# A change to a kernel

A Trainium2 kernel in raw Bass. Each change is traced through the code before it is run; then its result is given, and at the end why.

## The inputs

From the reference program:

~~~python
kernel_name = 'mk_perceiver_d2_seqx_r4_9baca3'
~~~

The reference program's inputs, by name, type and shape:

~~~text
x: float32 [1, 128, 256]
ctx_1024: float32 [1, 12544, 256]
mask_BxSxS2_bf1: bool [1, 128, 12544]
L0_xattn_Wq: float32 [256, 256]
L0_xattn_Wkv: float32 [256, 512]
L0_xattn_Wo: float32 [256, 256]
L0_attn_Wq: float32 [256, 768]
L0_attn_Wk: float32 [256, 768]
L0_attn_Wv: float32 [256, 1536]
L0_attn_Wg: float32 [256, 1536]
L0_attn_Wo: float32 [1536, 256]
L0_attn_conv_q: float32 [768, 4]
L0_attn_conv_k: float32 [768, 4]
L0_attn_conv_v: float32 [1536, 4]
L0_attn_Wgk: float32 [256, 12]
L0_attn_Wb: float32 [256, 12]
L0_attn_b_b: float32 [12]
L0_attn_A_log: float32 [12]
L0_attn_dt_bias: float32 [12]
L0_attn_g_norm_weight: float32 [128]
L0_ffn_router_w: float32 [8, 256]
L0_ffn_router_b: float32 [8]
L0_ffn_expert_w: float32 [8, 256, 256]
L0_ffn_expert_b: float32 [8, 256]
L1_xattn_Wq: float32 [256, 256]
L1_xattn_bq: float32 [256]
L1_xattn_Wk: float32 [256, 256]
L1_xattn_bk: float32 [256]
L1_xattn_Wv: float32 [256, 256]
L1_xattn_bv: float32 [256]
L1_attn_Wqkv: float32 [768, 256]
L1_attn_Wout: float32 [256, 256]
L1_attn_Wgate: float32 [256, 256]
L1_attn_bgate: float32 [256]
L1_attn_decay_param: float32 [16]
L1_ffn_Wg: float32 [256, 8]
L1_ffn_bg: float32 [8]
L1_ffn_We: float32 [8, 256, 256]
L1_ffn_be: float32 [8, 256]
~~~

## The kernel

This version passes the check below. Parts that the changes do not touch are left out, as marked.

~~~python
from contextlib import ExitStack
import concourse.bass as bass
from concourse import mybir
F32 = mybir.dt.float32
BF16 = mybir.dt.bfloat16
U8 = mybir.dt.uint8
ALU = mybir.AluOpType
ACT = mybir.ActivationFunctionType
AX = mybir.AxisListType
P = 128
D = 256
DC = D // P
# ... lines 13 to 40 left out
GH = 4
# ... lines 42 to 44 left out
E = 8
HL, DL = 16, 16
def build(nc, a, out):
# ... lines 48 to 50 left out
    def S(name):
        if name not in sems:
            sems[name] = nc.alloc_semaphore(name)
        return sems[name]
# ... lines 55 to 64 left out
    def nth(name):
        counts[name] = counts.get(name, 0) + 1
        return counts[name]
    def bc(ap, axis, shape):
        return ap.unsqueeze(axis).to_broadcast(shape)
    def wcols(w, c=DC):
        return w.rearrange("(c p) n -> p c n", c=c)
    def sb(st, name, shape, dt=F32):
        return st.enter_context(nc.sbuf_tensor(name, shape, dt))
    def running_maximum(dve, x, c, s, mx, top, run, reads, steps):
        dve.wait_ge(S("smread" + x), reads * (c + 1))
        dve.tensor_reduce(top[:], mx[:], AX.X, ALU.max).then_inc(S("maxstep" + x), 1)
        dve.wait_ge(S("maxstep" + x), steps * c + 1)
        dve.tensor_tensor(run[:, s], run[:, 1 - s], top[:], ALU.max).then_inc(S("maxstep" + x), 1)
        dve.wait_ge(S("maxstep" + x), steps * c + 2)
    with ctx:
        psum = ctx.enter_context(nc.psum_tensor("bank", [P, 8, 512], F32))
        bank = [psum[:, i, :] for i in range(8)]
        bankb = [b.bitcast(BF16) for b in bank]
        keep = ctx.enter_context(ExitStack())
        xres = sb(keep, "xres", [P, D])
        ident = sb(keep, "ident", [P, P])
# ... lines 87 to 93 left out
        stats = sb(keep, "stats", [P, 6])
        mv = sb(keep, "mv", [P, 2])
        rstd = sb(keep, "rstd", [P, 1])
        xn = sb(keep, "xn", [P, D])
        hT = sb(keep, "hT", [P, DC, P])
        def ln_dve(dve, tag):
            dve.bn_stats(stats[:], xres[:]).then_inc(S(tag + "_stats"), 1)
            dve.wait_ge(S(tag + "_stats"), nth(tag + "_stats"))
            dve.bn_aggr(mv[:], stats[:]).then_inc(S(tag + "_var"), 1)
            dve.wait_ge(S(tag + "_var"), nth(tag + "_var"))
            dve.wait_ge(S(tag + "_rstd"), 2)
            dve.tensor_scalar(xn[:], xres[:], mv[:, 0:1], rstd[:, 0:1], ALU.subtract, ALU.mult).then_inc(S(tag + "_xn"), 1)
            dve.wait_ge(S(tag + "_xn"), nth(tag + "_xn"))
        def ln_pool(pool, tag):
            pool.wait_ge(S(tag + "_var"), 1)
            pool.tensor_scalar(rstd[:], mv[:, 1:2], LN_EPS, None, ALU.add).then_inc(S(tag + "_rstd"), 1)
            pool.wait_ge(S(tag + "_rstd"), nth(tag + "_rstd"))
            pool.tensor_tensor(rstd[:], rstd[:], mhalf[:, 0:1], ALU.pow).then_inc(S(tag + "_rstd"), 1)
# ... lines 112 to 117 left out
        def spin(pe, b, n):
            for _ in range(n):
                pe.matmul(bank[b][:, 0:P], ident[:], ident[:], start=True, stop=True)
        def ln_act(act, tag, b):
            act.wait_ge(S(tag + "_xnT"), 1)
            act.copy(hT[:].rearrange("p k t -> p (k t)"), bank[b][:, 0:D]).then_inc(S(tag + "_hT"), 1)
# ... lines 124 to 146 left out
        def load_later_weights(eng, part):
            def get(dst, src):
                eng.dma_start(dst, src).then_inc(S("gw_in"), 16)
# ... lines 150 to 227 left out
        def load_quarters(eng, tile, m, name):
            rows = m.rearrange("(i t) d -> t i d", t=SQ)
            for j in range(P // SQ):
                eng.dma_start(tile[j * SQ:(j + 1) * SQ], rows[:, :, j * QC:(j + 1) * QC]).then_inc(S(name), 16)
# ... lines 232 to 261 left out
        def first_sync(sp):
            sp.dma_start(xres[:], a["x"].rearrange("b q d -> (b q) d")).then_inc(S("x_in"), 16)
# ... lines 264 to 266 left out
        def first_gpsimd(pool):
            pool.memset(mhalf[:], -0.5).then_inc(S("mhalf"), 1)
            pool.wait_ge(S("mhalf"), 1)
            pool.memset(ident[:], 0.0).then_inc(S("ident"), 1)
            pool.wait_ge(S("ident"), nth("ident"))
            pool.affine_select(out=ident[:], in_=ident[:], compare_op=ALU.not_equal, fill=1.0, base=0,
                                          pattern=[[-1, P]], channel_multiplier=1).then_inc(S("ident"), 1)
            pool.wait_ge(S("ident"), nth("ident"))
# ... lines 275 to 289 left out
        def first_tensor(pe):
            pe.wait_ge(S("ident"), 2)
# ... lines 292 to 317 left out
        with nc.Block() as block:
            @block.gpsimd
            def _(pool):
                first_gpsimd(pool)
                pool.tensor_copy(identb[:], ident[:]).then_inc(S("identb"), 1)
# ... lines 323 to 355 left out
                def parts(c, k):
# ... lines 357 to 364 left out
                    pool.tensor_tensor(kh[:, 1, b], f, kh[:, 0, b], ALU.subtract).then_inc(S("k21"), 1)
                    pool.wait_ge(S("k21"), 4 * c + k + 1)
                    pool.tensor_tensor(f, f, kh[:, 0, b], ALU.subtract).then_inc(S("kr1"), 1)
                    pool.wait_ge(S("kr1"), 4 * c + k + 1)
                    pool.tensor_tensor(kh[:, 2, b], f, kh[:, 1, b], ALU.subtract).then_inc(S("k31"), 1)
# ... lines 370 to 420 left out
            def _(pe):
# ... lines 422 to 510 left out
                def step(c, s, n, plan=PE0):
# ... lines 512 to 532 left out
            def _(dve):
                first_vector(dve)
                def side(op, c, s, n):
# ... lines 536 to 562 left out
                    elif op[0] == "M":
# ... lines 564 to 569 left out
                        dve.tensor_tensor(dm0[:, s], run0[:, 1 - s], run0[:, s], ALU.subtract).then_inc(S("dm0"), 1)
                def rescale(c, s):
                    dve.wait_ge(S("acc0"), 4 * c + 1)
                    dve.wait_ge(S("f0"), c + 1)
                    dve.tensor_tensor(acc0[:], acc0[:], bc(f0[:, s, :], 2, [P, H0, D0 + 1]), ALU.mult).then_inc(S("acc0"), 1)
                    for half in range(2):
                        dve.wait_ge(S("acc0"), 4 * c + 2 + half)
                        dve.tensor_tensor(acc0[:, :, D0], acc0[:, :, D0], den0[:, s, :, half],
                                          ALU.add).then_inc(S("acc0"), 1)
                    dve.wait_ge(S("ob0"), c + 1)
                    dve.tensor_tensor(acc0[:, :, 0:D0], acc0[:, :, 0:D0],
                                      bank[OB][:, 0:D].rearrange("p (h d) -> p h d", h=H0),
                                      ALU.add).then_inc(S("acc0"), 1)
                def penalty(c, s, n):
# ... lines 584 to 586 left out
                    dve.tensor_scalar(pen0[:], mask0[:, s], MASKED, -MASKED, ALU.mult,
                                      ALU.add).then_inc(S("pen0"), 1)
# ... lines 589 to 607 left out
                def step(c, s, n):
# ... lines 609 to 619 left out
                def last(c, s, n):
# ... lines 621 to 628 left out
            def _(act):
                first_scalar(act)
                def side(op, c, s, n):
# ... lines 632 to 639 left out
                    elif op[0] == "W":
                        act.wait_ge(S("WT1_psum"), 1)
                        act.copy(WTq[:].rearrange("p k o -> p (k o)"), bank[OB]).then_inc(S("WT1"), 1)
# ... lines 643 to 670 left out
                    elif op[0] == "F":
                        act.wait_ge(S("dm0"), c + 1)
                        act.activation(f0[:, s, :], dm0[:, s, :], ACT.Exp).then_inc(S("f0"), 1)
                def exps(c, s, half, h):
# ... lines 675 to 678 left out
                def take_exps(t):
                    act.wait_ge(S("pt0"), t + 1)
                    act.wait_ge(S("pv0"), CT * (NCH - 1))
                    act.copy(pT0[:, t].rearrange("p h q -> p (h q)"), bank[SX[t % 4]][:]).then_inc(S("pTa0"), 1)
                def read_out(c):
                    act.wait_ge(S("pv0"), CT * (c + 1))
                    act.wait_ge(S("acc0"), 4 * c + 1)
                    act.copy(ots0[:], bank[OT][:, 0:H0 // 2 * P]).then_inc(S("ots0"), 1)
                for op in ACT0[1:5] + ("W0",) + ACT0[5:]:
                    side(op, 0, 0, 0)
                def step(c, s, n):
# ... lines 690 to 697 left out
                def last(c, s, n):
# ... lines 699 to 748 left out
        def b4(i):
            return bank[i][:].rearrange("p (h t) -> p h t", h=GH)
# ... lines 751 to 755 left out
        with nc.Block() as block:
# ... lines 757 to 764 left out
            def _(pool):
# ... lines 766 to 770 left out
                def add_taps(g):
# ... lines 772 to 774 left out
                    pool.tensor_tensor(c, t[3], t[2], ALU.add).then_inc(S("tapsum"), 1)
                    pool.wait_ge(S("tapsum"), nth("tapsum"))
                    pool.tensor_tensor(c, c, t[1], ALU.add).then_inc(S("tapsum"), 1)
                    pool.wait_ge(S("tapsum"), nth("tapsum"))
                    pool.tensor_tensor(c, c, t[0], ALU.add).then_inc(S("convp"), 1)
# ... lines 780 to 786 left out
                pool.tensor_tensor(DT[:], Ec[:], bc(tri[:], 1, [P, NH, P]), ALU.mult).then_inc(S("DT"), 1)
# ... lines 788 to 792 left out
                pool.tensor_tensor(sg[:], sg[:], bc(gnw[:], 1, [P, NH, DV]), ALU.mult).then_inc(S("sgw"), 1)
# ... lines 794 to 797 left out
            def _(dve):
# ... lines 799 to 802 left out
                dve.reciprocal(rd0[:], rd0[:]).then_inc(S("o0step"), 1)
# ... lines 804 to 807 left out
                dve.tensor_tensor(o3, acc0[:, :, 0:D0], bc(rd0[:], 2, [P, H0, D0]), ALU.mult).then_inc(S("o0"), 1)
                dve.wait_ge(S("o0"), nth("o0"))
                dve.wait_ge(S("x1_psum"), 1)
                dve.tensor_tensor(xres[:], xres[:], bank[6][:, 0:D], ALU.add).then_inc(S("x1"), 1)
# ... lines 812 to 814 left out
                dve.tensor_tensor(gz[:], bank[7][:, 0:2 * NH], gbias[:], ALU.add).then_inc(S("gstep"), 1)
# ... lines 816 to 825 left out
                dve.tensor_scalar(ge[:], ge[:], 1.0, None, ALU.add).then_inc(S("ge1"), 1)
                dve.wait_ge(S("ge1"), nth("ge1"))
                dve.reciprocal(beta[:], ge[:, NH:]).then_inc(S("beta"), 1)
                dve.wait_ge(S("beta"), nth("beta"))
                dve.wait_ge(S("softplus"), 1)
                dve.tensor_tensor(gp[:], gp[:], ge[:, 0:NH], ALU.add).then_inc(S("gstep"), 1)
# ... lines 832 to 835 left out
                dve.tensor_tensor(R[:], bc(tri[:], 1, [P, NH, P]), bc(gk[:], 2, [P, NH, P]), ALU.mult).then_inc(S("R"), 1)
# ... lines 837 to 852 left out
                dve.tensor_scalar(nk[:], bank[ZB[0]][:, 0:NH], 1e-6, None, ALU.add).then_inc(S("nk"), 1)
                dve.wait_ge(S("nk"), 1)
                dve.reciprocal(ck[:], nk[:]).then_inc(S("ck"), 1)
                dve.wait_ge(S("ck"), 1)
                dve.tensor_tensor(ck[:], ck[:], beta[:], ALU.mult).then_inc(S("ck"), 1)
                for g in range(NG):
# ... lines 859 to 862 left out
                    dve.tensor_tensor(U[:, hb(g)], AT[:, hb(g)], bc(level[:, 0], 1, [P, GH, P]), ALU.mult).then_inc(S("Ustep"), 1)
                    dve.wait_ge(S("Ustep"), g + 1)
                    dve.tensor_tensor(U[:, hb(g)], U[:, hb(g)], bc(ident[:], 1, [P, GH, P]), ALU.add).then_inc(S("U1"), 1)
                    dve.wait_ge(S("U1"), g + 1)
                    dve.transpose(X[:, hb(g)], U[:, hb(g)]).then_inc(S("X1"), 1)
                def values_rows(g):
                    dve.wait_ge(S("vT"), g + 1)
                    dve.tensor_tensor(vt[:, hb(g)], b4(SIDE[g]), bc(rk[:, hb(g)], 2, [P, GH, P]), ALU.mult).then_inc(S("vt"), 1)
# ... lines 871 to 873 left out
                for n in range(1, NL + 1):
                    for g in range(NG):
# ... lines 876 to 879 left out
                        dve.tensor_tensor(Z[:, hb(g)], b4(ZB[g]), bc(level[:, n], 1, [P, GH, P]), ALU.mult).then_inc(S("Z"), 1)
                    if n == NL:
                        query_rows(2)
                    for g in range(NG):
                        dve.wait_ge(S("XZ"), NG * (n - 1) + g + 1)
                        if n < NL:
                            if n == 1:
                                dve.wait_ge(S("X1"), g + 1)
                            dve.tensor_tensor(X[:, hb(g)], X[:, hb(g)], b4(XB[g]), ALU.subtract).then_inc(S("X"), 1)
                        else:
                            dve.wait_ge(S("U"), NG * (NL - 2) + g + 1)
                            dve.tensor_tensor(U[:, hb(g)], U[:, hb(g)], b4(XB[g]), ALU.subtract).then_inc(S("U5"), 1)
                    if n == 3:
                        dve.wait_ge(S("n2q"), 1)
                        dve.tensor_scalar(tq[:], bank[SIDE[0]][:, 0:NH], 1e-6, DV * LN_EPS * DK, ALU.add, ALU.mult).then_inc(S("tq"), 1)
# ... lines 895 to 901 left out
                for g in range(NG):
                    dve.wait_ge(S("dmm"), g + 1)
                    dve.wait_ge(S("w"), g + 1)
                    dve.tensor_tensor(w[HALF:, hb(g)], w[HALF:, hb(g)], b4(ZB[g])[HALF:], ALU.subtract).then_inc(S("dl"), 1)
                dve.wait_ge(S("sgw"), 1)
                dve.wait_ge(S("tq"), 1)
                def normalised(g):
                    dve.wait_ge(S("og"), g + 1)
                    dve.wait_ge(S("rms"), g + 1)
                    dve.tensor_tensor(oh[:, hb(g)], oh[:, hb(g)], bc(ss[:, hb(g)], 2, [P, GH, DV]), ALU.mult).then_inc(S("on"), 1)
                for g in range(NG):
                    dve.wait_ge(S("osq"), g + 1)
                    dve.tensor_reduce(ss[:, hb(g)], Z[:, hb(g)], AX.X, ALU.add).then_inc(S("ss"), 1)
                    dve.wait_ge(S("ss"), 2 * g + 1)
                    dve.tensor_tensor(ss[:, hb(g)], ss[:, hb(g)], tq[:, hb(g)], ALU.add).then_inc(S("ss"), 1)
                    dve.tensor_tensor(oh[:, hb(g)], b4(XB[g]), sg[:, hb(g)], ALU.mult).then_inc(S("og"), 1)
# ... lines 918 to 921 left out
                dve.tensor_tensor(xres[:], xres[:], bank[SIDE[0]][:, 0:D], ALU.add).then_inc(S("x2"), 1)
                dve.wait_ge(S("x2"), nth("x2"))
            @block.scalar
            def _(act):
# ... lines 926 to 933 left out
                def keep_rows(g):
                    b0, n = GROUPS[g]
                    act.wait_ge(S("cproj"), g + 1)
                    act.copy(xpad[:, b0:b0 + n, TAPS - 1:], b4(GBANK[g])[:, 0:n]).then_inc(S("qcopy"), 1)
# ... lines 938 to 952 left out
                def gate(g):
                    act.wait_ge(S("gproj"), g + 1)
                    act.activation(sg[:, hb(g)], b4(SIDE[g]), ACT.Silu).then_inc(S("sg"), 1)
# ... lines 956 to 966 left out
                act.copy(oT0[:].rearrange("p k t -> p (k t)"), bank[7][:, 0:D]).then_inc(S("o0T"), 1)
# ... lines 968 to 971 left out
                act.activation(nA[:], nA[:], ACT.Exp).then_inc(S("nA"), 1)
                act.wait_ge(S("ge_in"), 1)
                act.activation(ge[:], ge[:], ACT.Exp).then_inc(S("ge"), 1)
# ... lines 975 to 986 left out
                for g in range(NG):
                    act.wait_ge(S("dsum"), g + 1)
                    act.activation(Ek[:, hb(g)], b4(DB[g]), ACT.Exp).then_inc(S("Ek"), 1)
# ... lines 990 to 1020 left out
                for g in range(NG):
                    act.wait_ge(S("wmm"), g + 1)
                    act.copy(w[:, hb(g)], b4(XB[g])).then_inc(S("w"), 1)
                for g in range(NG):
                    act.wait_ge(S("zmm"), g + 1)
                    act.copy(Z[HALF:, hb(g)], b4(ZB[g])[HALF:]).then_inc(S("z"), 1)
                for g in range(NG):
                    act.wait_ge(S("omm"), g + 1)
                    act.activation(Z[:, hb(g)], b4(XB[g]), ACT.Square).then_inc(S("osq"), 1)
                def expert(i):
                    act.wait_ge(S("e0T_psum"), i + 1)
                    act.copy(eT0[:, :, i, :], bank[EBANK[i]][:].rearrange("p (k o) -> p k o", k=DC)).then_inc(S("e0T"), 1)
                for i in range(4):
                    expert(i)
                for g in range(NG):
                    act.wait_ge(S("oT_psum"), g + 1)
                    act.copy(oT[:, hb(g)], b4(ZB[g])).then_inc(S("oT"), 1)
# ... lines 1038 to 1043 left out
            def _(pe):
                def heads(g, b, lhs, rhs, name, transpose=False):
                    for j in range(GH):
                        h = g * GH + j
                        o = bank[b][:, j * P:(j + 1) * P]
                        ins = pe.transpose(o, lhs(h), ident[:]) if transpose else \
                            pe.matmul(o, lhs(h), rhs(h), start=True, stop=True)
                    ins.then_inc(S(name), 1)
                def project(g):
                    b0, n = GROUPS[g]
                    for j in range(n):
                        b = b0 + j
                        for k in range(DC):
                            ins = pe.matmul(bank[GBANK[g]][:, j * P:(j + 1) * P], Wc[:, k, b * P:(b + 1) * P], hT[:, k, :],
                                            start=(k == 0), stop=(k == DC - 1))
                    ins.then_inc(S("cproj"), 1)
                def gate(g):
                    for k in range(DC):
                        ins = pe.matmul(bank[SIDE[g]][:], hT[:, k, :], Wg[:, k, g * 512:(g + 1) * 512],
# ... lines 1063 to 1091 left out
                spin(pe, 4, 2)
                pe.wait_ge(S("o0"), 1)
                for k in range(DC):
                    ins = pe.transpose(bank[7][:, k * P:(k + 1) * P], o0[:, k * P:(k + 1) * P], ident[:])
# ... lines 1096 to 1104 left out
                spin(pe, 3, 2)
                pe.wait_ge(S("ln1_hT"), 1)
                pe.wait_ge(S("gw_in"), 16 * GW_LOADS)
                for k in range(DC):
                    ins = pe.matmul(bank[7][:, 0:2 * NH], hT[:, k, :], Wgb[:, k, :], start=(k == 0), stop=(k == DC - 1))
# ... lines 1110 to 1122 left out
                spin(pe, 2, 5)
# ... lines 1124 to 1132 left out
                for n in range(1, NL + 1):
                    for g in range(NG):
# ... lines 1135 to 1144 left out
                        heads(g, ZB[g], lambda h: AT[:, h], lambda h: X[:, h], "Zmm")
# ... lines 1146 to 1152 left out
                    for g in range(NG):
# ... lines 1154 to 1156 left out
                        if n < NL:
                            heads(g, XB[g], lambda h: U[:, h], lambda h: Z[:, h], "XZ")
                        else:
                            heads(g, XB[g], lambda h: Z[:, h], lambda h: U[:, h], "XZ")
# ... lines 1161 to 1171 left out
                for g in range(NG):
# ... lines 1173 to 1177 left out
                    heads(g, SIDE[g], lambda h: cv[:, 2 * KB + h], None, "vT", True)
                for g in range(NG):
                    pe.wait_ge(S("U5"), g + 1)
                    pe.wait_ge(S("vt"), g + 1)
                    heads(g, XB[g], lambda h: U[:, h], lambda h: vt[:, h], "wmm")
# ... lines 1183 to 1196 left out
                for g in range(NG):
                    pe.wait_ge(S("dl"), g + 1)
                    heads(g, XB[g], lambda h: at[:, h], lambda h: w[:, h], "omm")
                def expert(i):
                    if i in (2, 3, 7):
                        pe.wait_ge(S("e0T"), EFREED[i])
                    if EBANK[i] in XB and i < 7:
                        pe.wait_ge(S("og"), XB.index(EBANK[i]) + 1)
                    for k in range(DC):
                        for c in range(DC):
                            ins = pe.transpose(bank[EBANK[i]][:, (k * DC + c) * P:(k * DC + c + 1) * P],
                                               ew[:, i * DC + c, k * P:(k + 1) * P], ident[:])
                    ins.then_inc(S("e0T_psum"), 1)
                pe.wait_ge(S("ew0_in"), 16)
                for i in range(4):
                    expert(i)
                for g in range(NG):
                    pe.wait_ge(S("on"), g + 1)
                    heads(g, ZB[g], lambda h: oh[:, h], None, "oT_psum", True)
                    if g == 0:
                        expert(4)
                        expert(5)
                    if g:
                        into_rows(g - 1)
                into_rows(NG - 1)
                expert(6)
                expert(7)
# ... lines 1224 to 1230 stand in the diff
            rw = sb(mo, "rw" + tag, [E, D])
            rb = sb(mo, "rb" + tag, [P, E])
            eb = sb(mo, "eb" + tag, [E, D])
            order = sb(mo, "order" + tag, [P, E])
            lg = sb(mo, "lg" + tag, [P, E])
            lx = sb(mo, "lx" + tag, [P, E])
            best = sb(mo, "best" + tag, [P, 1])
            pick = sb(mo, "pick" + tag, [P, E])
            eq = sb(mo, "eq" + tag, [P, E])
            chosen = sb(mo, "chosen" + tag, [P, E])
# ... lines 1241 to 1246 stand in the diff
                if last:
                    pe.wait_ge(S(n("eT")), 2 * g + 2)
# ... lines 1249 to 1254 stand in the diff
                if router_rows:
                    sp.dma_start(rw[:], router).then_inc(S(n("rw_in")), 16)
                else:
                    sp.dma_start(rwT[:], wcols(router)).then_inc(S(n("rw_in")), 16)
                sp.dma_start(rb[:], router_bias.partition_broadcast(P)).then_inc(S(n("rb_in")), 16)
                sp.dma_start(eb[:], expert_bias).then_inc(S(n("eb_in")), 16)
                if loads:
                    loads(sp)
                if last:
                    sp.wait_ge(S(n("x")), 1)
                    sp.dma_start(out.rearrange("b q d -> (b q) d"), xres[:]).then_inc(S("out"), 16)
                    sp.wait_ge(S("out"), 16)
            def mixture_gpsimd(pool):
                for e in range(E):
                    pool.memset(order[:, e:e + 1], float(E - e)).then_inc(S(n("order")), 1)
                ln_pool(pool, n("ln"))
                if clears:
                    clears(pool)
            def mixture_tensor(pe):
                if last:
                    pe.wait_ge(S(n("eT")), 5)
                spin(pe, 3 if last else 7, 6 if last else 3)
                ln_pe(pe, n("ln"), 0)
                spin(pe, 3 if last else 7, 2)
                pe.wait_ge(S(n("rw_in")), 16)
                if router_rows:
                    for k in range(DC):
                        ins = pe.transpose(bank[1][:, k * E:(k + 1) * E], rw[:, k * P:(k + 1) * P], ident[0:E, 0:E])
                    ins.then_inc(S(n("rwT_psum")), 1)
                    pe.wait_ge(S(n("rwT")), 1)
                pe.wait_ge(S(n("ln_hT")), 1)
                if last:
                    pe.wait_ge(S(n("eT")), E)
# ... lines 1288 to 1300 stand in the diff
                    act.copy(rwT[:].rearrange("p k e -> p (k e)"), bank[1][:, 0:DC * E]).then_inc(S(n("rwT")), 1)
                ln_act(act, n("ln"), 0)
                act.wait_ge(S(n("shifted")), 1)
                act.activation(ex[:], lx[:], ACT.Exp).then_inc(S(n("ex")), 1)
# ... lines 1305 to 1314 stand in the diff
                dve.tensor_scalar(lx[:], lg[:], best[:, 0:1], None, ALU.subtract).then_inc(S(n("shifted")), 1)
                dve.wait_ge(S(n("shifted")), nth(n("shifted")))
                dve.wait_ge(S(n("order")), E)
                for r in range(top):
                    if r:
                        dve.scalar_tensor_tensor(out=lg[:], in0=pick[:], scalar=LOWEST, in1=lg[:], op0=ALU.mult,
                                                     op1=ALU.add).then_inc(S(n("step")), 1)
                        dve.wait_ge(S(n("step")), nth(n("step")))
                        dve.tensor_reduce(best[:], lg[:], AX.X, ALU.max).then_inc(S(n("step")), 1)
                        dve.wait_ge(S(n("step")), nth(n("step")))
                    dve.tensor_scalar(eq[:], lg[:], best[:, 0:1], None, ALU.is_ge).then_inc(S(n("step")), 1)
                    dve.wait_ge(S(n("step")), nth(n("step")))
                    dve.tensor_tensor(eq[:], eq[:], order[:], ALU.mult).then_inc(S(n("step")), 1)
                    dve.wait_ge(S(n("step")), nth(n("step")))
                    dve.tensor_reduce(best[:], eq[:], AX.X, ALU.max).then_inc(S(n("step")), 1)
                    dve.wait_ge(S(n("step")), nth(n("step")))
                    dve.tensor_scalar(pick[:], eq[:], best[:, 0:1], None, ALU.is_ge).then_inc(S(n("step")), 1)
                    dve.wait_ge(S(n("step")), nth(n("step")))
                    if r:
                        dve.tensor_tensor(chosen[:], chosen[:], pick[:], ALU.add).then_inc(S(n("step")), 1)
                        dve.wait_ge(S(n("step")), nth(n("step")))
                    else:
                        dve.tensor_copy(chosen[:], pick[:]).then_inc(S(n("step")), 1)
                        dve.wait_ge(S(n("step")), nth(n("step")))
                dve.wait_ge(S(n("ex")), 1)
                dve.tensor_tensor(wt[:], ex[:], chosen[:], ALU.mult).then_inc(S(n("step")), 1)
                dve.wait_ge(S(n("step")), nth(n("step")))
                dve.tensor_reduce(total[:], ex[:] if top == 1 else wt[:], AX.X, ALU.add).then_inc(S(n("step")), 1)
                dve.wait_ge(S(n("step")), nth(n("step")))
# ... lines 1344 to 1358 stand in the diff
        QAT = DC * 10 * P
        OAT = QAT + H1 * P
        lT = home[:, 0:QAT].rearrange("p (k b o) -> p k b o", k=DC, b=10)
        qrows = home[0:KONES, QAT:OAT].bitcast(BF16).rearrange("r (s h q) -> r s h q", s=2, h=H1)
        ots1 = home[:, OAT:OAT + GH * P]
        o1 = home[:, OAT + GH * P:OAT + GH * P + D]
        blk16 = home[:, OAT + GH * P + D:OAT + GH * P + D + P]
        qf = home[:, OAT + GH * P + D + P:OAT + GH * P + 2 * D + P].rearrange("p (b q) -> p b q", b=DC)
        q3 = home[:, OAT + GH * P + 2 * D + P:OAT + GH * P + 2 * D + P + 3 * DC * P // 2].bitcast(BF16).rearrange(
            "p (t b q) -> p t b q", t=3, b=DC)
        dec = sb(lw, "dec", [P, DC])
        bg = sb(lw, "bg", [P, DC])
        xb = ExitStack()
        acc1 = sb(xb, "acc1", [P, H1, D1 + 1])
        bv1 = sb(xb, "bv1", [P, D])
        rd1 = sb(xb, "rd1", [P, H1])
        l1 = ExitStack()
        R1, PR = 3, 8
        krows = [sb(l1, f"krows{half}", [KONES, R1, H1, HW[half]], BF16) for half in range(2)]
        v1 = sb(l1, "v1", [P, R1, CT, VW])
# ... lines 1379 to 1390 left out
        GPARTS = 4
        def gather(sp, c, half):
            for part in range(GPARTS):
                heads = slice(part * H1 // GPARTS, (part + 1) * H1 // GPARTS)
                sp.dma_start(krows[half][0:KROWS, c % R1, heads].rearrange("r h m -> r (h m)"),
                             kscr[half][c].rearrange("j (d h) b m -> (j d) (h b) m", d=D1)[:, heads].rearrange("r h m -> r (h m)")
# ... lines 1397 to 1401 left out
        def l1_loads(sp):
# ... lines 1403 to 1406 left out
            for c in range(DC):
                sp.dma_start(dec[:, c:c + 1], dp[c].unsqueeze(1).to_broadcast([HL // DC, DL]).unsqueeze(2)
# ... lines 1409 to 1433 left out
        moe0 = experts("moe0", a["L0_ffn_router_w"], True, a["L0_ffn_router_b"], a["L0_ffn_expert_b"], 1, False,
# ... lines 1435 to 1469 left out
        def second_sync(sp):
# ... lines 1471 to 1475 left out
            def late_weights(sp, part):
                if part == 0:
# ... lines 1478 to 1514 left out
        def second_gpsimd(pool):
            def maximum(c):
# ... lines 1517 to 1523 left out
                pool.tensor_tensor(neg1[:], neg1[:], n31[:, 0, 0:H1], ALU.subtract).then_inc(S("maxstep1"), 1)
# ... lines 1525 to 1527 left out
                pool.tensor_tensor(n31[:, 2, 0:H1], neg1[:], n31[:, 1, 0:H1], ALU.subtract).then_inc(S("n31"), 1)
                if some(c - 1):
                    pool.wait_ge(S("f1"), c - 1)
                pool.tensor_tensor(dm1[:, s], run1[:, 1 - s], run1[:, s], ALU.subtract).then_inc(S("dm1"), 1)
            def rescale(c):
                pool.wait_ge(S("acc1"), 2 * c + 1)
                pool.wait_ge(S("f1"), c + 1)
                pool.tensor_tensor(acc1[:], acc1[:], bc(f1[:, c % 2, :], 2, [P, H1, D1 + 1]), ALU.mult).then_inc(S("acc1"), 1)
            def block_mask():
                pool.memset(blk16[:], 1.0).then_inc(S("blk16"), 1)
                pool.wait_ge(S("blk16"), nth("blk16"))
                v = blk16[:].rearrange("p (b u) -> p b u", u=DL)
                pool.affine_select(out=v, in_=v, compare_op=ALU.is_ge, fill=0.0, base=0,
                                              pattern=[[-DL, P // DL], [0, DL]], channel_multiplier=1).then_inc(S("blk16"), 1)
                pool.wait_ge(S("blk16"), nth("blk16"))
                pool.affine_select(out=v, in_=v, compare_op=ALU.is_ge, fill=0.0, base=DL - 1,
                                              pattern=[[DL, P // DL], [0, DL]], channel_multiplier=-1).then_inc(S("blk16"), 1)
# ... lines 1545 to 1561 left out
        def second_tensor(pe):
# ... lines 1563 to 1636 left out
            for b in range(DC):
                for i in range(DC):
                    ins = pe.matmul(bank[5][:, b * P:(b + 1) * P], WTq[:, i, b * P:(b + 1) * P],
                                    hT[:, i, :], start=(i == 0), stop=(i == DC - 1))
            ins.then_inc(S("q1_psum"), 1)
            pe.wait_ge(S("lraw_in"), 48)
            for i, b in enumerate(LB):
                for k in range(DC):
                    for c in range(2):
                        ins = pe.transpose(bank[b][:, (k * 2 + c) * P:(k * 2 + c + 1) * P],
                                           lraw[:, 2 * i + c, k * P:(k + 1) * P], ident[:])
# ... lines 1648 to 1659 left out
            def pick_rows(i):
                pe.wait_ge(S("lT"), (0, 0, 1, 2)[i])
# ... lines 1662 to 1670 left out
            pe.wait_ge(S("lT"), len(LB))
            for n, op in enumerate(PRO1):
# ... lines 1673 to 1682 left out
                elif n > len(PRO1) - 5:
                    spin(pe, 6, 2)
# ... lines 1685 to 1702 left out
        def second_vector(dve):
            def query():
                dve.wait_ge(S("q1_psum"), 1)
                for b in range(DC):
                    dve.tensor_scalar(qf[:, b], bank[5][:, b * P:(b + 1) * P], b1[:, 0, b:b + 1], S1,
                                                ALU.add, ALU.mult).then_inc(S("qf"), 1)
# ... lines 1709 to 1711 left out
                dve.tensor_tensor(qf[:], qf[:], q3[:, 0], ALU.subtract).then_inc(S("qf"), 1)
# ... lines 1713 to 1715 left out
                dve.tensor_tensor(q3[:, 2], qf[:], q3[:, 1], ALU.subtract).then_inc(S("q3"), 1)
# ... lines 1717 to 1734 left out
            def add_values(c):
                dve.wait_ge(S("acc1"), 2 * c + 2)
                dve.wait_ge(S("ob1"), c + 1)
                dve.tensor_tensor(acc1[:], acc1[:],
                                  bank[sm_bank(("R", c, 0))].rearrange("p (h d) -> p h d", h=H1)[:, :, 0:D1 + 1],
                                  ALU.add).then_inc(S("acc1"), 1)
# ... lines 1741 to 1747 left out
            ln_dve(dve, "ln2")
            dve.wait_ge(S("bv1_in"), 16)
            dve.tensor_tensor(xres[:], xres[:], bv1[:], ALU.add).then_inc(S("x3"), 1)
# ... lines 1751 to 1763 left out
        def second_scalar(act):
            def rows_of_maximum(c):
                act.wait_ge(S("mt1"), c + 1)
                act.copy(n3T1[:, c % 2, :], bankb[sm_bank(("M", c, 0))][0:3 * HP, 0:P]).then_inc(S("n3T1"), 1)
                act.wait_ge(S("dm1"), c + 1)
                act.activation(f1[:, c % 2, :], dm1[:, c % 2, :], ACT.Exp).then_inc(S("f1"), 1)
            def softmax(c, u):
# ... lines 1771 to 1774 left out
                act.activation(p1[:, g % PR, :], bank[ST1[g % 3]][:], ACT.Exp).then_inc(S("exp1"), 1)
            ln_act(act, "ln2", 4)
            for i, b in enumerate(LB):
                act.wait_ge(S("lT_psum"), i + 1)
                act.copy(lT[:, :, 2 * i:2 * i + 2, :], bank[b][:].rearrange("p (k c o) -> p k c o", k=DC, c=2)
                         ).then_inc(S("lT"), 1)
            for i in range(NPICK):
                act.wait_ge(S("qpick_psum"), i + 1)
                act.copy(qrows[0:KROWS, 0].rearrange("r (b l) q -> r l b q", b=DC)[:, 2 * i:2 * i + 2],
                         bank[PBANK[i]][0:KROWS].rearrange("r (l b q) -> r l b q", l=2, b=DC)).then_inc(S("qpicked"), 1)
            def take_late(i):
# ... lines 1786 to 1788 left out
                act.copy(v1late[:, i, 0:H1 * (D1 + 1)].rearrange("p (h d) -> p h d", h=H1)[:, :, 0:D1],
# ... lines 1790 to 1793 left out
            act.activation(dec[:], dec[:], ACT.Exp, scale=-1.0).then_inc(S("edec"), 1)
# ... lines 1795 to 1798 left out
                softmax(0, u)
            for c in range(NCH):
                for t in range(CT):
                    for k in range(SLOTS):
                        if k < 2:
                            for u in (4 * t + 2 * k + 4, 4 * t + 2 * k + 5):
                                if u < UNITS:
                                    softmax(c, u)
                                elif c + 1 < NCH:
                                    softmax(c + 1, u - UNITS)
                        for kind, d, h in plan1(c, t, k):
                            if kind == "M":
                                rows_of_maximum(d)
        moe0[0].close()
        l1.close()
        la = ExitStack()
        eT1 = sb(la, "eT1", [P, DC, E, D])
        qkv = sb(la, "qkv", [P, 6, P])
        ng = sb(la, "ng", [P, 4, P])
# ... lines 1818 to 1830 stand in the diff
            dve.wait_ge(S("lstep"), nth("lstep"))
            o3 = o1[:].rearrange("p (h d) -> p h d", h=H1)
            dve.tensor_tensor(o3, acc1[:, :, 0:D1], bc(rd1[:], 2, [P, H1, D1]), ALU.mult).then_inc(S("lstep"), 1)
            dve.wait_ge(S("lstep"), nth("lstep"))
            dve.tensor_tensor(xres[:], xres[:], o1[:], ALU.add).then_inc(S("lstep"), 1)
            dve.wait_ge(S("lstep"), nth("lstep"))
            ln_dve(dve, "ln3")
            dve.wait_ge(S("edec"), 1)
            dve.tensor_scalar(dec[:], dec[:], 1.0, None, ALU.add).then_inc(S("decstep"), 1)
            dve.wait_ge(S("decstep"), nth("decstep"))
            dve.reciprocal(dec[:], dec[:]).then_inc(S("decstep"), 1)
# ... lines 1842 to 1892 stand in the diff
            expert(2)
            act.wait_ge(S("gate_psum"), 1)
            for c in range(DC):
                act.activation(gl[:, c], bank[6][:, c * P:(c + 1) * P], ACT.Sigmoid,
                               bias=bg[:, c:c + 1]).then_inc(S("gate"), 1)
# ... lines 1898 to 1903 stand in the diff
                for k in range(DC):
                    for c in range(DC):
# ... lines 1906 to 1947 stand in the diff
                moe0[1](sp)
                second_sync(sp)
                sp.wait_ge(S("ln3_xn"), 1)
                moe1[1](sp)
            @block.gpsimd
            def _(pool):
                moe0[2](pool)
                second_gpsimd(pool)
                linear_gpsimd(pool)
                moe1[2](pool)
            @block.tensor
            def _(pe):
                moe0[3](pe)
                second_tensor(pe)
                linear_tensor(pe)
                moe1[3](pe)
            @block.scalar
            def _(act):
                moe0[4](act)
                second_scalar(act)
                linear_scalar(act)
                moe1[4](act)
            @block.vector
            def _(dve):
# ... lines 1972 to 1974 left out
                moe1[5](dve)
        moe1[0].close()
        la.close()
# ... lines 1978 to 1996 left out
~~~

## The check

Each version is built for the chip and then run in the instruction-level simulator with its race detector on. The run must end, and the outputs must be finite and agree with the reference within bounds. A version can fail by a data race, a semaphore race, a deadlock, NaN or inf, wrong values, a read of memory that it has not written, or a refusal by the build. The simulator fills memory that was never written with NaN and refuses most reads of bytes that still belong to an earlier tile.

## Change 1, to the kernel above

~~~diff
--- before.py
+++ after.py
@@ -1224,7 +1224,7 @@
         gd.close()
         xa.close()
         gw.close()
-        def experts(tag, router, router_rows, router_bias, expert_bias, top, last, loads=None, clears=None, turned=None):
+        def experts(tag, router, router_rows, router_bias, expert_bias, top, last, loads=None, clears=None, turned=None, x=xres):
             mo = ExitStack()
             eT = turned
             rwT = sb(mo, "rwT" + tag, [P, DC, E])
@@ -1241,6 +1241,7 @@
             ex = sb(mo, "ex" + tag, [P, E])
             total = sb(mo, "total" + tag, [P, 1])
             wt = sb(mo, "wt" + tag, [P, E])
+            wr = sb(mo, "wr" + tag, [P, E])
             wtT = rw[:, 0:P]
             n = lambda name: tag + name
             def product(pe, g):
@@ -1249,6 +1250,11 @@
                 b = (5, 6, 7, 0)[g]
                 for k in range(DC):
                     ins = pe.matmul(bank[b][:], hT[:, k, :], eT[:, k, 2 * g:2 * g + 2].rearrange("p e o -> p (e o)"),
+                                    start=(k == 0), stop=(k == DC - 1))
+                ins.then_inc(S(n("y")), 1)
+            def single_product(pe, e):
+                for k in range(DC):
+                    ins = pe.matmul(bank[0][:, e % 2 * D:(e % 2 + 1) * D], hT[:, k, :], eT[:, k, e, :],
                                     start=(k == 0), stop=(k == DC - 1))
                 ins.then_inc(S(n("y")), 1)
             def mixture_sync(sp):
@@ -1288,13 +1294,15 @@
                 for k in range(DC):
                     ins = pe.matmul(bank[2][:, 0:E], hT[:, k, :], rwT[:, k, :], start=(k == 0), stop=(k == DC - 1))
                 ins.then_inc(S(n("logits_psum")), 1)
-                for g in range(E // 2):
+                for g in range(E // 2 - 1):
                     product(pe, g)
                 pe.wait_ge(S(n("wt")), 1)
                 pe.transpose(bank[1][0:E, 0:P], wt[:], ident[:]).then_inc(S(n("wtT_psum")), 1)
+                single_product(pe, E - 2)
                 pe.wait_ge(S(n("wtT")), 1)
                 pe.wait_ge(S(n("eb_in")), 16)
                 pe.matmul(bank[2][:, 0:D], wtT[:], eb[:], start=True, stop=True).then_inc(S(n("bias_psum")), 1)
+                single_product(pe, E - 1)
             def mixture_scalar(act):
                 if router_rows:
                     act.wait_ge(S(n("rwT_psum")), 1)
@@ -1305,10 +1313,18 @@
                 act.wait_ge(S(n("wtT_psum")), 1)
                 act.copy(wtT[:], bank[1][0:E, 0:P]).then_inc(S(n("wtT")), 1)
             def mixture_vector(dve):
-                ln_dve(dve, n("ln"))
+                dve.bn_stats(stats[:], x[:]).then_inc(S(n("ln_stats")), 1)
+                dve.wait_ge(S(n("ln_stats")), 1)
+                dve.bn_aggr(mv[:], stats[:]).then_inc(S(n("ln_var")), 1)
+                dve.wait_ge(S(n("ln_var")), 1)
+                dve.tensor_scalar(xn[:], x[:], mv[:, 0:1], None, ALU.subtract).then_inc(S(n("ln_xn")), 1)
+                if x is not xres:
+                    dve.tensor_copy(xres[:], x[:]).then_inc(S(n("x_copy")), 1)
                 dve.wait_ge(S(n("rb_in")), 16)
+                dve.wait_ge(S(n("ln_rstd")), 2)
                 dve.wait_ge(S(n("logits_psum")), 1)
-                dve.tensor_tensor(lg[:], bank[2][:, 0:E], rb[:], ALU.add).then_inc(S(n("step")), 1)
+                dve.scalar_tensor_tensor(out=lg[:], in0=bank[2][:, 0:E], scalar=rstd[:, 0:1], in1=rb[:], op0=ALU.mult,
+                                         op1=ALU.add).then_inc(S(n("step")), 1)
                 dve.wait_ge(S(n("step")), nth(n("step")))
                 dve.tensor_reduce(best[:], lg[:], AX.X, ALU.max).then_inc(S(n("step")), 1)
                 dve.wait_ge(S(n("step")), nth(n("step")))
@@ -1344,15 +1360,23 @@
                 dve.reciprocal(total[:], total[:]).then_inc(S(n("step")), 1)
                 dve.wait_ge(S(n("step")), nth(n("step")))
                 dve.tensor_scalar(wt[:], wt[:], total[:, 0:1], None, ALU.mult).then_inc(S(n("wt")), 1)
-                dve.wait_ge(S(n("wt")), nth(n("wt")))
+                dve.wait_ge(S(n("wt")), 1)
+                dve.tensor_scalar(wr[:], wt[:], rstd[:, 0:1], None, ALU.mult).then_inc(S(n("wr")), 1)
+                dve.wait_ge(S(n("wr")), 1)
+                if x is not xres:
+                    dve.wait_ge(S(n("x_copy")), 1)
                 for e in range(E):
-                    dve.wait_ge(S(n("y")), e // 2 + 1)
+                    if e == E - 1:
+                        dve.wait_ge(S(n("bias_psum")), 1)
+                        dve.tensor_tensor(xres[:], xres[:], bank[2][:, 0:D], ALU.add).then_inc(S(n("step")), 1)
+                        dve.wait_ge(S(n("step")), nth(n("step")))
+                    dve.wait_ge(S(n("y")), e // 2 + 1 + e // (E - 1))
                     dve.scalar_tensor_tensor(out=xres[:], in0=bank[(5, 6, 7, 0)[e // 2]][:, (e % 2) * D:(e % 2 + 1) * D],
-                                                 scalar=wt[:, e:e + 1], in1=xres[:], op0=ALU.mult, op1=ALU.add).then_inc(S(n("step")), 1)
-                    dve.wait_ge(S(n("step")), nth(n("step")))
-                dve.wait_ge(S(n("bias_psum")), 1)
-                dve.tensor_tensor(xres[:], xres[:], bank[2][:, 0:D], ALU.add).then_inc(S(n("x")), 1)
-                dve.wait_ge(S(n("x")), nth(n("x")))
+                                                 scalar=wr[:, e:e + 1], in1=xres[:], op0=ALU.mult, op1=ALU.add
+                                                 ).then_inc(S(n("step" if e < E - 1 else "x")), 1)
+                    if e < E - 1:
+                        dve.wait_ge(S(n("step")), nth(n("step")))
+                dve.wait_ge(S(n("x")), 1)
             return mo, mixture_sync, mixture_gpsimd, mixture_tensor, mixture_scalar, mixture_vector
         lw = ExitStack()
         lraw = sb(lw, "lraw", [P, 10, D])
@@ -1818,13 +1842,15 @@
         kvp = sb(la, "kvp", [P, DC, P])
         scan = sb(la, "scan", [P, 4, P])
         qs = sb(la, "qs", [P, DC, P])
-        rden = sb(la, "rden", [P, DC, P])
+        den = sb(la, "den", [P, HL])
         ol = sb(la, "ol", [P, DC, P])
         gl = sb(la, "gl", [P, DC, P])
         spare = sb(la, "spare", [P, 1])
         EB = (0, 1, 2, 7)
         def linear_gpsimd(pool):
             ln_pool(pool, "ln3")
+        def two_blocks(i):
+            return bank[i][:, 0:D].rearrange("p (c t) -> p c t", c=DC)
         def linear_vector(dve):
             dve.wait_ge(S("acc1"), 2 * NCH + 1)
             dve.reciprocal(rd1[:], acc1[:, :, D1]).then_inc(S("lstep"), 1)
@@ -1842,51 +1868,57 @@
             dve.wait_ge(S("decstep"), nth("decstep"))
             dve.tensor_scalar(dec[:], dec[:], 1e-8, None, ALU.max).then_inc(S("dec"), 1)
             dve.wait_ge(S("dec"), 1)
-            q4 = qkv[:, 0:4]
+            q, k, v = (qkv[:, DC * i:DC * i + DC] for i in range(3))
+            eq, ek = ng[:, 0:DC], ng[:, DC:2 * DC]
             dve.wait_ge(S("qkv_psum"), 1)
-            dve.tensor_scalar(ng[:], b4(3), 0.0, None, ALU.min).then_inc(S("ng"), 1)
-            dve.wait_ge(S("eng"), 1)
-            dve.scalar_tensor_tensor(out=q4, in0=b4(3), scalar=0.0, in1=ng[:], op0=ALU.max,
-                                     op1=ALU.add).then_inc(S("phi"), 1)
-            dve.wait_ge(S("phi"), 1)
+            dve.tensor_scalar(gl[:], two_blocks(3), 0.0, None, ALU.max).then_inc(S("pos"), 1)
+            dve.wait_ge(S("pos"), nth("pos"))
+            dve.wait_ge(S("exps"), 1)
+            dve.scalar_tensor_tensor(out=k, in0=ek, scalar=1.0, in1=gl[:], op0=ALU.min, op1=ALU.add).then_inc(S("phi"), 1)
+            dve.wait_ge(S("phi"), nth("phi"))
             for c in range(DC):
                 d = dec[:, c:c + 1].to_broadcast([P, P])
-                dve.tensor_tensor_scan(scan[:, 2 + c], d, qkv[:, 2 + c], 0.0, ALU.mult, ALU.add).then_inc(S("lstep"), 1)
-                dve.wait_ge(S("lstep"), nth("lstep"))
-                dve.tensor_tensor(qs[:, c], qkv[:, c], scan[:, 2 + c], ALU.mult).then_inc(S("qs"), 1)
+                dve.tensor_tensor_scan(scan[:, 2 + c], d, k[:, c], 0.0, ALU.mult, ALU.add).then_inc(S("kscan"), 1)
+            dve.wait_ge(S("qkv_psum"), 2)
+            dve.tensor_scalar(ol[:], two_blocks(4), 0.0, None, ALU.max).then_inc(S("pos"), 1)
+            dve.wait_ge(S("pos"), nth("pos"))
+            dve.wait_ge(S("exps"), 2)
+            dve.scalar_tensor_tensor(out=q, in0=eq, scalar=1.0, in1=ol[:], op0=ALU.min, op1=ALU.add).then_inc(S("phi"), 1)
+            dve.wait_ge(S("phi"), nth("phi"))
+            dve.wait_ge(S("kscan"), DC)
+            dve.tensor_tensor(qs[:], q, scan[:, 2:4], ALU.mult).then_inc(S("qs"), 1)
             dve.wait_ge(S("vl"), 1)
-            dve.tensor_tensor(kvp[:], qkv[:, 2:4], qkv[:, 4:6], ALU.mult).then_inc(S("lstep"), 1)
+            dve.tensor_tensor(kvp[:], k, v, ALU.mult).then_inc(S("lstep"), 1)
             dve.wait_ge(S("lstep"), nth("lstep"))
             for c in range(DC):
                 d = dec[:, c:c + 1].to_broadcast([P, P])
-                dve.tensor_tensor_scan(scan[:, c], d, kvp[:, c], 0.0, ALU.mult, ALU.add).then_inc(S("lstep"), 1)
-                dve.wait_ge(S("lstep"), nth("lstep"))
-            dve.tensor_tensor(ol[:], qkv[:, 0:2], scan[:, 0:2], ALU.mult).then_inc(S("lstep"), 1)
+                dve.tensor_tensor_scan(scan[:, c], d, kvp[:, c], 0.0, ALU.mult, ALU.add).then_inc(S("vscan"), 1)
             dve.wait_ge(S("den_psum"), 1)
-            dve.tensor_scalar(rden[:], bank[5][:, 0:D].rearrange("p (c t) -> p c t", c=DC), 1e-6, None, ALU.max).then_inc(S("lstep"), 1)
-            dve.wait_ge(S("lstep"), nth("lstep") + 1)
-            dve.reciprocal(rden[:], rden[:]).then_inc(S("rden"), 1)
-            dve.wait_ge(S("rden"), nth("rden"))
-            dve.tensor_tensor(ol[:], ol[:], rden[:], ALU.mult).then_inc(S("ol"), 1)
-            dve.wait_ge(S("ol"), nth("ol"))
-            dve.tensor_tensor(kvp[:], ol[:], qkv[:, 4:6], ALU.subtract).then_inc(S("mixstep"), 1)
+            dve.tensor_scalar(den[:], bank[5][:, D:D + HL], 1e-6, None, ALU.max).then_inc(S("lstep"), 1)
+            dve.wait_ge(S("lstep"), nth("lstep"))
+            dve.reciprocal(den[:], den[:]).then_inc(S("rden"), 1)
+            dve.wait_ge(S("vscan"), DC)
+            dve.tensor_tensor(ol[:], q, scan[:, 0:2], ALU.mult).then_inc(S("lstep"), 1)
+            dve.wait_ge(S("lstep"), nth("lstep"))
+            dve.wait_ge(S("rden_psum"), 1)
+            dve.tensor_tensor(ol[:], ol[:], two_blocks(3), ALU.mult).then_inc(S("ol"), 1)
+            dve.wait_ge(S("ol"), 1)
+            dve.tensor_tensor(kvp[:], ol[:], v, ALU.subtract).then_inc(S("mixstep"), 1)
             dve.wait_ge(S("mixstep"), nth("mixstep"))
             dve.wait_ge(S("gate"), DC)
-            dve.tensor_tensor(kvp[:], kvp[:], gl[:], ALU.mult).then_inc(S("mixstep"), 1)
-            dve.wait_ge(S("mixstep"), nth("mixstep"))
-            dve.tensor_tensor(kvp[:], kvp[:], qkv[:, 4:6], ALU.add).then_inc(S("mixed"), 1)
+            dve.tensor_tensor(kvp[:], kvp[:], gl[:], ALU.mult).then_inc(S("mixed"), 1)
             dve.wait_ge(S("x5_psum"), 1)
-            dve.tensor_tensor(xres[:], xres[:], bank[5][:, 0:D], ALU.add).then_inc(S("x5"), 1)
-            dve.wait_ge(S("x5"), nth("x5"))
         def linear_scalar(act):
             def expert(i):
                 act.wait_ge(S("moe1eT_psum"), i + 1)
                 act.copy(eT1[:, :, i, :], bank[EB[i % 4]][:].rearrange("p (k o) -> p k o", k=DC)).then_inc(S("moe1eT"), 1)
             ln_act(act, "ln3", 0)
-            act.wait_ge(S("ng"), 1)
-            act.activation(ng[:], ng[:], ACT.Exp).then_inc(S("eng"), 1)
+            act.wait_ge(S("qkv_psum"), 1)
+            act.activation(ng[:, DC:2 * DC], two_blocks(3), ACT.Exp).then_inc(S("exps"), 1)
             act.wait_ge(S("qkv_psum"), 2)
-            act.copy(qkv[:, 4:6], bank[4][:, 0:D].rearrange("p (c t) -> p c t", c=2)).then_inc(S("vl"), 1)
+            act.activation(ng[:, 0:DC], two_blocks(4), ACT.Exp).then_inc(S("exps"), 1)
+            act.wait_ge(S("qkv_psum"), 3)
+            act.copy(qkv[:, 2 * DC:3 * DC], two_blocks(5)).then_inc(S("vl"), 1)
             expert(0)
             expert(1)
             act.activation(spare[:], bg[:, 0:1], ACT.Sigmoid)
@@ -1898,6 +1930,8 @@
             for i in range(3, E):
                 expert(i)
         def linear_tensor(pe):
+            def wout(k):
+                return lT[:, k, 6:8, :].rearrange("p c o -> p (c o)")
             def expert(i):
                 if i >= 4:
                     pe.wait_ge(S("moe1eT"), i - 3)
@@ -1906,42 +1940,52 @@
                         ins = pe.transpose(bank[EB[i % 4]][:, (k * DC + c) * P:(k * DC + c + 1) * P],
                                            ew[:, i * DC + c, k * P:(k + 1) * P], ident[:])
                 ins.then_inc(S("moe1eT_psum"), 1)
-            spin(pe, 6, 9)
+            spin(pe, 6, 17)
             ln_pe(pe, "ln3", 0)
             spin(pe, 6, 2)
             pe.wait_ge(S("ln3_hT"), 1)
-            for b in range(6):
-                o = bank[3][:, b * P:(b + 1) * P] if b < 4 else bank[4][:, (b - 4) * P:(b - 3) * P]
-                for k in range(DC):
-                    ins = pe.matmul(o, lT[:, k, b, :], hT[:, k, :], start=(k == 0), stop=(k == DC - 1))
-                if b in (3, 5):
-                    ins.then_inc(S("qkv_psum"), 1)
+            for i, part in ((3, 1), (4, 0), (5, 2)):
+                for c in range(DC):
+                    for k in range(DC):
+                        ins = pe.matmul(bank[i][:, c * P:(c + 1) * P], lT[:, k, DC * part + c, :], hT[:, k, :],
+                                        start=(k == 0), stop=(k == DC - 1))
+                ins.then_inc(S("qkv_psum"), 1)
             pe.wait_ge(S("moe1ew_in"), 16)
             expert(0)
             expert(1)
-            spin(pe, 6, 7)
-            pe.wait_ge(S("qs"), DC)
-            pe.matmul(bank[5][:, 0:D], blk16[:], qs[:].rearrange("p c t -> p (c t)"), start=True,
-                      stop=True).then_inc(S("den_psum"), 1)
+            spin(pe, 6, 5)
+            pe.wait_ge(S("qs"), 1)
+            for c in range(DC):
+                ins = pe.matmul(bank[5][:, D + c * (HL // DC):D + (c + 1) * (HL // DC)], qs[:, c, :],
+                                blk16[:].rearrange("p (h d) -> p h d", d=DL)[:, :, 0], start=True, stop=True)
+            ins.then_inc(S("den_psum"), 1)
+            pe.wait_ge(S("vl"), 1)
+            pe.matmul(bank[4][:, 0:D], ident[:], xres[:], start=True, stop=False)
+            for k in range(DC):
+                pe.matmul(bank[4][:, 0:D], qkv[:, 2 * DC + k, :], wout(k), start=False, stop=False)
+            pe.wait_ge(S("rden"), 1)
+            for c in range(DC):
+                heads = den[:, c * (HL // DC):(c + 1) * (HL // DC)]
+                ins = pe.transpose(bank[3][:, c * P:(c + 1) * P], bc(heads, 2, [P, HL // DC, DL]).rearrange("p h d -> p (h d)"), ident[:])
+            ins.then_inc(S("rden_psum"), 1)
             expert(2)
-            expert(3)
-            spin(pe, 6, 10)
+            spin(pe, 6, 3)
             pe.wait_ge(S("ol"), 1)
             for b in range(DC):
                 for k in range(DC):
                     ins = pe.matmul(bank[6][:, b * P:(b + 1) * P], lT[:, k, 8 + b, :], ol[:, k, :],
                                     start=(k == 0), stop=(k == DC - 1))
             ins.then_inc(S("gate_psum"), 1)
+            expert(3)
             expert(4)
-            expert(5)
             pe.wait_ge(S("mixed"), 1)
             for k in range(DC):
-                ins = pe.matmul(bank[5][:, 0:D], kvp[:, k, :], lT[:, k, 6:8, :].rearrange("p c o -> p (c o)"),
-                                start=(k == 0), stop=(k == DC - 1))
+                ins = pe.matmul(bank[4][:, 0:D], kvp[:, k, :], wout(k), start=False, stop=(k == DC - 1))
             ins.then_inc(S("x5_psum"), 1)
+            expert(5)
             expert(6)
             expert(7)
-        moe1 = experts("moe1", a["L1_ffn_Wg"], False, a["L1_ffn_bg"], a["L1_ffn_be"], 2, True, turned=eT1)
+        moe1 = experts("moe1", a["L1_ffn_Wg"], False, a["L1_ffn_bg"], a["L1_ffn_be"], 2, True, turned=eT1, x=bank[4][:, 0:D])
         with nc.Block() as block:
             @block.sync
             def _(sp):
~~~

### Trace

1. Hunks in order.
   - `experts` gains `x=xres`.
   - `wr` [P, 8] is added.
   - `product` now covers g = 0..2. `single_product` writes bank 0 halves for experts 6 and 7.
   - The DVE LayerNorm is written out: `xn` is only centred, and `rstd` moves into `lg` and `wr`. `x_copy` is new.
   - The update loop takes the bias before expert 7 and ends on `x`.
   - `rden` becomes `den` [P, 16], and `two_blocks` is new.
   - The linear part puts k in bank 3, q in bank 4 and v in bank 5. It adds semaphores `pos`, `exps`, `kscan`, `vscan` and `rden_psum`.
   - Denominators go to bank 5 columns 256..271, are transposed back into bank 3, and the residual is summed in bank 4.
   - `moe1` gets `x=bank[4][:, 0:D]`.

2. Is the moved `rstd` still the same arithmetic? `xn` = x − mean, so hT and every product lack the factor rstd. The logits get it through `scalar=rstd[:, 0:1]` before `rb` is added. Expert products get it through `wr = wt * rstd`. The bias product uses `wtT`, taken from unscaled `wt`, which is right for `eb`. `dve.wait_ge(S(n("ln_rstd")), 2)` stands before the first `rstd` read. The next pool write of `rstd` follows `ln2_var`, which DVE raises after waiting on `wr`. Values agree.

3. Without a DVE wait on `ln_xn`, can `mv` or `xn` be overwritten early? The next write of either is the next LayerNorm. DVE first waits for `logits_psum`, which PE raises after transposing `xn` and receiving hT. That chain closes it.

4. The update loop for e = 0, 1, 5, 6, 7 waits for y of 1, 1, 3, 4, 5. PE increments y three times in `product`, a fourth in `single_product(6)` and a fifth in `single_product(7)`. Banks are 5, 5, 7, 0, 0, and halves are e % 2, matching `e % 2 * D`. At e = 7 the bias add increments `step` and waits on it, then the update raises `x`. `step` has an `nth` for each increment. The output DMA waits for `x` ≥ 1, now on the last update. Counts close.

5. Does PE write bank 0 while DVE reads it? The e = 6 read needs y ≥ 4, and PE may write columns 256..511 for expert 7 without waiting for that read. The bytes are disjoint, but PSUM collisions are by bank and quadrant, as the Trainium skill says in its PSUM page. No semaphore orders these two. In time, PE writes shortly after `wtT`, while DVE has six dependent updates before e = 6. They are unordered, and overlap is unlikely. This stays open as a bank-level risk.

6. The linear part starts with PE filling bank 3 (k), 4 (q) and 5 (v), with `qkv_psum` reaching 1, 2, 3. ACT writes `ng[:, 2:4]` from bank 3 and then `ng[:, 0:2]` from bank 4; `ek` and `eq` name those halves. min(exp(z), 1) + max(z, 0) equals the old exp(min(z, 0)) + max(z, 0). In the arithmetic, an overflowing exp would be cut to 1 by the min. Every read of `ng` follows `exps` 1 or 2.

7. DVE reads bank 3 in `tensor_scalar(gl[:], two_blocks(3)...)` and ACT reads it in its Exp, both released by `qkv_psum` ≥ 1. No value is written, so this is not a byte race. On silicon a ScalarE read against a VectorE read in one bank and quadrant collides. Whether the race detector counts read against read cannot be told from the printed lines. Bank 4 has the same pair.

8. Bank 5: ACT copies v out of columns 0..255 and raises `vl`. PE writes columns 256..271 after `pe.wait_ge(S("qs"), 1)` only, and its `vl` wait comes later. `qs` implies `exps` 2 but not `vl`. ACT issues the copy directly after the second Exp, while DVE still runs phi and the `qs` product, so the copy probably finishes first. Bytes are disjoint, and `start=True` clears bits rather than data. This is another unordered bank pair.

9. Is the bank 4 accumulation sound? PE overwrites q after `qs`, which implies both q reads are complete (`pos` 2 and `exps` 2). The group is ident·xres with start, two v products and two `kvp` products, with stop on the last. Matmuls in between use banks 3, 2, 6, 7 and 0, so no other start touches bank 4. The sum is xres + v·W + gate·(o − v)·W, the old result. `xres` is not written until `x_copy`, after `x5_psum`, and `moe1` writes no bank 4.

10. Denominator: `qs[:, c, :]` transposed against `blk16` columns 0, 16, .., 112 gives [t, 8] per c. All 16 columns are written before `den_psum`. DVE clamps, waits and inverts, raising `rden`. PE transposes each head's value repeated 16 times into bank 3, and DVE multiplies after `rden_psum`. The operand is `bc(...).rearrange("p h d -> p (h d)")`, with steps 1 and 0. Those two dims do not fold into one step. Whether the library keeps a grouped pattern or refuses it is not shown, and the Trainium skill does not say. This is a build risk.

11. Scratch reuse: `gl` is read by phi for k before ACT's sigmoid, which needs `gate_psum` and hence `ol`. `ol` scratch is read by phi for q, then rewritten after `phi` 2. `kvp` is rewritten only after `vscan` ≥ 2. `lstep` increments each have an `nth`, so the old `+ 1` disappears consistently.

12. Deadlock check: PE expert(3) moves behind the gate matmuls, and ACT already takes expert 3 after the gate. PE expert(4) and (5) need `moe1eT` 1 and 2, which ACT gives before waiting for `gate_psum`. Expert(6) needs 3, given by expert(2), and expert(7) needs 4. `moe1` spins into bank 3 after `mixed`, hence after the last bank 3 read. No cycle appears.

13. Operands: each DVE instruction has at most one PSUM tensor input, pool touches none, and `bn_stats` reads 256 fp32 from PSUM. SBUF grows by a 32-byte row per `wr`, against a 1 KiB `rden` replaced by 64 bytes.

14. Weighing: values, semaphores and byte-level order hold. What remains is bank sharing in steps 5, 7 and 8, and the folded broadcast of step 10. The riskiest new access is PE's overwrite of bank 4, closed by `pe.wait_ge(S("qs"), 1)`. The forecast is a pass, with a bank conflict as the main alternative.

Verdict before the run: it passes the check (chance of passing: 62 in 100).

### Result

The version was refused by the build.

~~~text
ValueError: Grouped output dimensions ["h", "d"] are not adjacent in the input
  line 2038, in kernel: build(nc, args, result)
  line 2002, in build: @block.tensor
  line 2006, in _: linear_tensor(pe)
  line 1969, in linear_tensor: ins = pe.transpose(bank[3][:, c * P:(c + 1) * P], bc(heads, 2, [P, HL // DC, DL]).rearrange("p h d -> p (h d)"), ident[:])
~~~

## Trying a fix

Step 10 names it: line 1969 groups "h" and "d", whose steps are 1 and 0 after `bc(heads, 2, ...)`. The repair must give the transpose a flat 128-column row. The reciprocal can write each value DL times into `qs`, which is free once `den_psum` is reached.

~~~diff
--- before.py
+++ after.py
@@ -1897,5 +1897,6 @@
             dve.tensor_scalar(den[:], bank[5][:, D:D + HL], 1e-6, None, ALU.max).then_inc(S("lstep"), 1)
             dve.wait_ge(S("lstep"), nth("lstep"))
-            dve.reciprocal(den[:], den[:]).then_inc(S("rden"), 1)
+            dve.reciprocal(qs[:].rearrange("p c t -> p (c t)").rearrange("p (h d) -> p h d", d=DL),
+                           bc(den[:], 2, [P, HL, DL])).then_inc(S("rden"), 1)
             dve.wait_ge(S("vscan"), DC)
             dve.tensor_tensor(ol[:], q, scan[:, 0:2], ALU.mult).then_inc(S("lstep"), 1)
@@ -1966,6 +1967,5 @@
             pe.wait_ge(S("rden"), 1)
             for c in range(DC):
-                heads = den[:, c * (HL // DC):(c + 1) * (HL // DC)]
-                ins = pe.transpose(bank[3][:, c * P:(c + 1) * P], bc(heads, 2, [P, HL // DC, DL]).rearrange("p h d -> p (h d)"), ident[:])
+                ins = pe.transpose(bank[3][:, c * P:(c + 1) * P], qs[:, c, :], ident[:])
             ins.then_inc(S("rden_psum"), 1)
             expert(2)
~~~

Both groupings of `qs` now fold contiguous steps, and the broadcast stays an unfolded DVE input. `den_psum` orders PE's last read of `qs` before the rewrite, and `rden` orders the rewrite before the transposes. No count or allocation changes. The scalar and vector bodies are built after the refused line, so a fault there could still show, as could the shared banks of steps 5, 7 and 8; a pass is more likely. Chance of passing: 77 in 100.

The patched version failed with a data race.

~~~text
PsumBankConflict: PSUM bank conflict (core 0): DVE READ(bank) and the earlier PE WRITE(bank) both use PSUM bank 0, partitions 0-31, and nothing orders them: the earlier instruction is PE instruction #1412 and engine DVE is only synchronized with PE instructions through #1409. Two engines may not access one 2048-byte PSUM bank within the same 32-partition quadrant at the same time, reads included and whether or not their bytes overlap (here partitions 0-127 on PE and 0-127 on DVE): the bank is one single-ported RAM per partition and the hardware does not arbitrate. On trn2 the NEFF runs to completion and NRT reports TRAINIUM_NC_ERROR_TYPE_PSUM_COLLISION (NRT_EXEC_COMPLETED_WITH_ERR, code 1004), a colliding read can return corrupted data and a colliding Activation or DVE write is mostly dropped; measured for every pairing of a PE write, an Activation read or write and a DVE read or write in one block, clean across quadrants and across banks. Order the two with a semaphore wait, or put them on different banks. (neuron-cc's scheduler fences such pairs, in a pass concourse does not run; T
~~~

### A second try, on top of the first

The first fault is gone: the build now runs, and a hidden one shows. The printed end of the message is cut. DVE's read of bank 0 is likely update e = 6, whose count `e // 2 + 1 + e // (E - 1)` is 4. That covers `single_product(pe, E - 2)`, fitting #1409. The bias matmul and the two of `single_product(pe, E - 1)` then fit #1410 to #1412, and those last two write bank 0's other half. The new split set this off. DVE must wait for y = 5 before e = 6; a second bank might collide with left-out users. The same slip stands in banks 3 and 4, where ACT's Exp and DVE's max are released by one `qkv_psum`, and in bank 5, where PE's denominator matmuls precede its `vl` wait. Those need ordering too.

~~~diff
--- before.py
+++ after.py
@@ -1371,5 +1371,5 @@
                         dve.tensor_tensor(xres[:], xres[:], bank[2][:, 0:D], ALU.add).then_inc(S(n("step")), 1)
                         dve.wait_ge(S(n("step")), nth(n("step")))
-                    dve.wait_ge(S(n("y")), e // 2 + 1 + e // (E - 1))
+                    dve.wait_ge(S(n("y")), e // 2 + 1 + e // (E - 2))
                     dve.scalar_tensor_tensor(out=xres[:], in0=bank[(5, 6, 7, 0)[e // 2]][:, (e % 2) * D:(e % 2 + 1) * D],
                                                  scalar=wr[:, e:e + 1], in1=xres[:], op0=ALU.mult, op1=ALU.add
@@ -1872,7 +1872,7 @@
             eq, ek = ng[:, 0:DC], ng[:, DC:2 * DC]
             dve.wait_ge(S("qkv_psum"), 1)
+            dve.wait_ge(S("exps"), 1)
             dve.tensor_scalar(gl[:], two_blocks(3), 0.0, None, ALU.max).then_inc(S("pos"), 1)
             dve.wait_ge(S("pos"), nth("pos"))
-            dve.wait_ge(S("exps"), 1)
             dve.scalar_tensor_tensor(out=k, in0=ek, scalar=1.0, in1=gl[:], op0=ALU.min, op1=ALU.add).then_inc(S("phi"), 1)
             dve.wait_ge(S("phi"), nth("phi"))
@@ -1881,7 +1881,7 @@
                 dve.tensor_tensor_scan(scan[:, 2 + c], d, k[:, c], 0.0, ALU.mult, ALU.add).then_inc(S("kscan"), 1)
             dve.wait_ge(S("qkv_psum"), 2)
+            dve.wait_ge(S("exps"), 2)
             dve.tensor_scalar(ol[:], two_blocks(4), 0.0, None, ALU.max).then_inc(S("pos"), 1)
             dve.wait_ge(S("pos"), nth("pos"))
-            dve.wait_ge(S("exps"), 2)
             dve.scalar_tensor_tensor(out=q, in0=eq, scalar=1.0, in1=ol[:], op0=ALU.min, op1=ALU.add).then_inc(S("phi"), 1)
             dve.wait_ge(S("phi"), nth("phi"))
@@ -1957,9 +1957,9 @@
             spin(pe, 6, 5)
             pe.wait_ge(S("qs"), 1)
+            pe.wait_ge(S("vl"), 1)
             for c in range(DC):
                 ins = pe.matmul(bank[5][:, D + c * (HL // DC):D + (c + 1) * (HL // DC)], qs[:, c, :],
                                 blk16[:].rearrange("p (h d) -> p h d", d=DL)[:, :, 0], start=True, stop=True)
             ins.then_inc(S("den_psum"), 1)
-            pe.wait_ge(S("vl"), 1)
             pe.matmul(bank[4][:, 0:D], ident[:], xres[:], start=True, stop=False)
             for k in range(DC):
~~~

For e = 6 and e = 7 the count is 5, so all PE writes of bank 0 precede both reads; e = 5 still waits for 3. PE reaches y = 5 without any update, and ACT reaches `exps` 2 and `vl` from `qkv_psum` alone, so no cycle forms. Each Exp now ends before DVE reads its bank, and the v copy before PE writes bank 5. The remaining risk is another bank pair with left-out lines, or a value error not yet reached. Chance of passing: 82 in 100.

The patched version passed the check.

The pass confirms the written-out reciprocal and the patched orders of banks 0, 3, 4 and 5 together; none of these orders was tested alone, and nothing was run on a chip. It cures the faults. Given up are update 6 beside expert 7's matmuls, DVE's maxima beside ACT's Exps, and the denominator matmuls beside ACT's copy of v. "The repair must give the transpose a flat 128-column row" was not tested: an ungrouped operand was not tried. That a second bank "might collide with left-out users" is a guess.

## Why change 1 failed

For these two dims to merge into one [step, count] pair the outer step would have to equal the inner step times the inner count, and 1 is not 16 × 0. The build's message gives the rule of adjacency, and the printed shapes give the arithmetic. Before the change a matmul with `blk16` gave every partition its head's sum, so `rden` was dense and nothing broadcast was grouped. The refused version made no program, so nothing of it reached a chip.

The hidden fault has its own rule: two engines need an order on one PSUM bank and quadrant even where their bytes differ or both only read. The Trainium skill says so in "PSUM — Partial Sum Buffer". Before the change `product` filled both halves of bank 0 before one increment of y, so the wait for 4 covered them. ACT took Exp of `ng` in SBUF after DVE's min, so it did not read bank 3, and v in bank 4 did not share a bank with the denominators in bank 5.

The trace in hindsight. Step 10 reached the operand and even said "Those two dims do not fold into one step", then left it as a build risk, and step 14 forecast a pass. It left open that the library might keep a grouped pattern, but "p (h d)" asks for one dim. Every other printed use of `bc` hands the broadcast over ungrouped, while printed groupings such as `"p k t -> p (k t)"` act on dense tiles. That contrast was readable beforehand.

Step 5 found the pair in bank 0 and the rule, then weighed it by timing: "overlap is unlikely". The first try's run shows that the check asks for an order, not for likely timing. Its message also answers the question of step 7, since it counts reads. The pairs of steps 7 and 8 were open in the same way. The patched version orders them before any run reported them, so no run shows how the check would have met them.

To carry over. When a change groups dims of more than one element in a broadcast access pattern, check whether the outer step equals the inner step times the inner count: where it does not, as with the step-0 inner dim under a step-1 outer dim here, the dims cannot be merged, and a dense copy made first avoids the grouping. When two engines share a PSUM bank and quadrant, look for the semaphore that orders them, and do not weigh disjoint bytes or likely timing in its place.
